# A change to a kernel

A Trainium2 kernel in raw Bass. Each change is traced through the code before it is run; then its result is given, and at the end why.

## The inputs

From the reference program:

~~~python
kernel_name = 'mk_gnn_resnorm_d2_gnn_r64_5e73b3'
~~~

The reference program's inputs, by name, type and shape:

~~~text
x: float32 [100000, 256]
src: int32 [25000]
dst: int32 [25000]
edge_attr_16: float32 [25000, 16]
edge_attr_4: float32 [25000, 4]
edge_weight: float32 [25000]
L1_gnn_W_up0: float32 [64, 64]
L1_gnn_W_up1: float32 [64, 64]
L1_gnn_M1: float32 [16, 64]
L1_gnn_M2: float32 [64, 64]
L1_gnn_M3: float32 [64, 64]
L1_gnn_M4: float32 [64, 256]
L1_gnn_W_lin0: float32 [64, 64]
L1_gnn_W_lin1: float32 [64, 64]
L1_gnn_Wsc0: float32 [64, 64]
L1_gnn_Wsc1: float32 [64, 64]
L1_gnn_Wc0: float32 [64, 5]
L1_gnn_Wc1: float32 [64, 4]
L1_gnn_WB0: float32 [64, 64]
L1_gnn_WB1: float32 [64, 64]
L1_gnn_gamma0: float32 [64]
L1_gnn_beta0: float32 [64]
L1_gnn_gamma1: float32 [64]
~~~

## The kernel

This version passes the check below. Parts that the changes do not touch are left out, as marked.

~~~python
from contextlib import ExitStack
import numpy as np
import concourse.bass as bass
import concourse.mybir as mybir
f32 = mybir.dt.float32
i32 = mybir.dt.int32
ALU = mybir.AluOpType
ACT = mybir.ActivationFunctionType
P = 128
D = 256
C = 64
TILES = 4
CHUNK = P * TILES
PAIR = 2 * P
# ... lines 15 to 25 left out
K_IDENT, K_DUP, K_LOW, K_HIGH, K_ONES, K_TRI, K_EYE2, K_PLANES = 0, 128, 256, 384, 512, 640, 768, 832
K_ROW127 = K_PLANES + 2 * D
K_ROW = K_ROW127 + P
# ... lines 29 to 32 left out
def tensors(nc, ctx, shapes):
    n_chunks, n_pairs = shapes["chunks"], shapes["pairs"]
    def sb(name, shape, dt=f32):
        return ctx.enter_context(nc.sbuf_tensor(name, shape, dt))
    t = Named()
    t.chunks, t.pairs, t.nodes = n_chunks, n_pairs, shapes["nodes"]
    t.const = sb("const", [P, K_ALL])
    t.matT = sb("matT", [P, 2, D])
    t.mix = sb("mix", [P, 2, D])
# ... lines 42 to 48 stand in the diff
    t.fold = sb("fold", [P, 2, D])
    t.eps = sb("eps", [P, 1])
    t.hidden = sb("hidden", [P, n_pairs, P])
    t.bd = sb("bd", [P, 8, P])
    t.m1 = sb("m1", [32, P])
    t.m23 = sb("m23", [P, 2, P])
# ... lines 55 to 60 left out
    t.dstf = sb("dstf", [P, 2 * n_pairs])
    t.last = sb("last", [P, 2 * n_pairs])
    t.put = sb("put", [P, 2 * n_pairs], i32)
    return t
def prepare(nc, d, t):
    n_pairs = t.pairs
    COLS = 2 * n_pairs
    with ExitStack() as ctx:
        def sb(name, shape, dt=f32):
            return ctx.enter_context(nc.sbuf_tensor(name, shape, dt))
        def ps(name, shape):
            return ctx.enter_context(nc.psum_tensor(name, shape, f32))
        def sem(name):
            return ctx.enter_context(nc.semaphore(name))
# ... lines 75 to 108 left out
        at = sb("at", [P, 4], i32)
# ... lines 110 to 115 left out
        with nc.Block() as block:
            @block.sync
            def _(sp):
                sp.dma_start(steps[:, :, :], d.steps).then_inc(s_steps, 16)
                sp.dma_start(t.const[:, :], d.const).then_inc(s_const, 16)
# ... lines 121 to 140 left out
            def _(pe):
# ... lines 142 to 160 left out
                nc.tensor.matmul(base[:, 0:1], t.const[:, K_TRI:K_TRI + P], run[:, COLS - 1:COLS],
                                 start=True, stop=True)
                nc.tensor.matmul(base[:, 1:2], t.const[:, K_ONES:K_ONES + P], run[:, COLS - 1:COLS],
# ... lines 164 to 172 left out
            def _(act):
# ... lines 174 to 176 left out
                nc.scalar.activation(trig[:, 0, :], mag[:, :], ACT.Sin, scale=-1.0, bias=half_pi[:, 0:1])\
                    .then_inc(s_trig, 1)
                def silus(p, u):
                    for n, out in enumerate((hid1[:, u % 2, :], hid2[:, u % 2, :], t.hidden[:, p, :])):
# ... lines 181 to 190 left out
            def _(v):
# ... lines 192 to 200 left out
                v.tensor_scalar(turns[:, :], turns[:, :], ROUND, None, ALU.subtract)
# ... lines 202 to 222 left out
                v.tensor_scalar(n_sets[:, :], cnt_f[:, :], ROUND, 1.0, ALU.subtract, ALU.max)
                v.drain().then_inc(s_recs, 1)
                v.wait_ge(s_edge, 112)
                v.tensor_copy(t.dstf[:, :], t.edge_idx[:, 1, :])
# ... lines 227 to 231 left out
                v.tensor_tensor(t.put[:, :], pos_f[:, :], t.dstf[:, :], ALU.add)
                v.drain()
            @block.gpsimd
            def _(pool):
# ... lines 236 to 240 left out
                with pool.Fori(0, COLS // 4) as it:
                    pool.wait_ge(s_put, it * 64 + 16)
                    pool.tensor_copy(at[:, :], pos[:, bass.ds(it * 4, 4)]).then_inc(s_at, 1)
                    pool.tensor_copy(moved[:, :, :], rec[:, bass.ds(it * 4, 4), :]).then_inc(s_at, 1)
                    pool.wait_ge(s_at, it * 2 + 2)
                    pool.sem_inc(s_prep, 1)
                    for c in range(4):
                        pool.indirect_dma_start(d.recs, bass.IndirectOffsetOnAxis(ap=at[:, c:c + 1], axis=0),
# ... lines 249 to 252 left out
def rotate(nc, d, t):
    with ExitStack() as ctx:
        def sb(name, shape, dt=f32):
            return ctx.enter_context(nc.sbuf_tensor(name, shape, dt))
        def sem(name):
            return ctx.enter_context(nc.semaphore(name))
# ... lines 259 to 267 left out
        add = sb("add", [P, 2, STEPS])
# ... lines 269 to 271 left out
        first = sb("first", [P, 1])
        at = sb("at_end", [P, 1], i32)
# ... lines 274 to 288 left out
        s_count, s_used, s_ends, s_mat, s_255, s_mapped, s_ij, s_done, s_tp, s_go = map(
            sem, ("s_count", "s_used", "s_ends", "s_mat", "s_255", "s_mapped", "s_ij", "s_mat_done", "s_tp_mat",
                  "s_go_set"))
        sets = d.recs[0:t.pairs * PAIR, :].rearrange("(s k) w -> s (k w)", k=STEPS)
        max_sets = t.pairs * PAIR // STEPS
        with nc.Block() as block:
# ... lines 295 to 304 left out
            def _(pe):
                pe.wait_ge(s_count, 16)
                n = pe.value_load(count[0:1, 0:1], min_val=1, max_val=max_sets)
                with pe.Fori(0, n) as s:
                    pe.wait_ge(s_ends, s + 1)
                    pe.sem_inc(s_go, 1)
                    g0 = pe.value_load(ends_i[0:1, 0:1], min_val=0, max_val=t.pairs * PAIR + max_sets)
# ... lines 312 to 329 left out
            def _(v):
# ... lines 331 to 343 left out
                kid = [t.const[:, K_ROW + b:K_ROW + b + 1] for b in range(2)]
                with v.Fori(0, n) as s:
                    v.wait_ge(s_loaded, s * 16 + 16)
                    v.tensor_tensor(wide[:, 1, 0:STEPS], ri, rj, ALU.max)
                    v.tensor_scalar(wide[:, 2, 0:STEPS], ri, float(D - 1), None, ALU.is_equal)
                    v.drain()
                    v.tensor_scalar(wide[:, 1, 0:STEPS], wide[:, 1, 0:STEPS], float(D), None, ALU.is_lt)
                    v.scalar_tensor_tensor(wide[:, 2, 0:STEPS], rj, float(D - 1), wide[:, 2, 0:STEPS],
                                           ALU.is_equal, ALU.max)
                    for b in range(2):
                        v.tensor_scalar(hit[:, b, :], ri, kid[b], None, ALU.is_equal)
                    v.drain()
                    v.tensor_tensor(wide[:, 0, 0:STEPS], wide[:, 1, 0:STEPS], wide[:, 2, 0:STEPS], ALU.max)
                    for b in range(2):
                        v.scalar_tensor_tensor(signed[:, b, :], rj, kid[b], hit[:, b, :], ALU.is_equal, ALU.subtract)
                    v.drain()
                    v.tensor_scalar(plain[:, :], wide[:, 0, 0:STEPS], -1.0, 1.0, ALU.mult, ALU.add)
                    for b in range(2):
                        v.scalar_tensor_tensor(hit[:, b, :], rj, kid[b], hit[:, b, :], ALU.is_equal, ALU.add)
                    v.tensor_tensor(left[:, :], wide[:, 0, :], t.const[:, K_DOWN:K_DOWN + STEPS + 1], ALU.mult)
                    v.reduce_sum(ends[:, 1:2], wide[:, 0, :], axis=mybir.AxisListType.X)
# ... lines 365 to 372 left out
                    for b in range(2):
                        v.scalar_tensor_tensor(coef[:, b, :], hit[:, b, :], 0.0, plain[:, :], ALU.is_equal, ALU.mult)
# ... lines 375 to 385 left out
                    g0 = v.value_load(ends_i[0:1, 0:1], min_val=0, max_val=t.pairs * PAIR + max_sets)
                    g1 = v.value_load(ends_i[0:1, 1:2], min_val=0, max_val=t.pairs * PAIR + max_sets)
                    with v.Fori(g0, g1) as g:
                        v.reduce_max(first[:, :], left[:, :], axis=mybir.AxisListType.X)
                        v.drain()
                        v.tensor_scalar(at[:, :], first[:, :], -1.0, float(STEPS + 1), ALU.mult, ALU.add)
                        v.scalar_tensor_tensor(left[:, :], left[:, :], first[:, 0:1], left[:, :], ALU.is_lt, ALU.mult)
                        v.drain()
                        k = v.value_load(at[0:1, 0:1], min_val=0, max_val=STEPS)
                        i_at, j_at, cos_at, sin_at = (recs[:, bass.ds(k, 1), w] for w in range(4))
                        rows = t.const[:, K_ROW:K_ROW + 2]
                        for ij in range(2):
                            v.tensor_scalar(is_ij[:, ij, :], rows, (i_at, j_at)[ij], None, ALU.is_equal)
                        v.tensor_scalar(clamped[:, :].unsqueeze(1), recs[:, bass.ds(k, 1), 0:2], float(D - 1), None,
                                        ALU.min)
                        v.drain()
                        for ij in range(2):
                            v.tensor_scalar(read[:, ij, :], rows, clamped[:, ij:ij + 1], None, ALU.is_equal)
                        v.scalar_tensor_tensor(only_i[:, :], is_ij[:, 1, :], 0.0, is_ij[:, 0, :],
                                               ALU.is_equal, ALU.mult)
                        v.tensor_scalar(part[:, 0, :], is_ij[:, 1, :], sin_at, None, ALU.mult)
                        v.drain()
                        for ij in range(2):
                            for b in range(2):
                                v.tensor_scalar(pick[:, ij, b, :], t.const[:, K_ONES:K_ONES + P],
# ... lines 411 to 415 left out
                        v.scalar_tensor_tensor(abc[:, 1, :], is_ij[:, 1, :], cos_at, part[:, 1, :], ALU.mult,
                                               ALU.subtract)
                        v.tensor_scalar(abc[:, 2, :], abc[:, 2, :], -1.0, 1.0, ALU.mult, ALU.add)
                        for b in range(2):
                            v.tensor_scalar(rest[:, b, :], mat[:, b, :], pmap[:, b, bass.ds(k, 1)], None, ALU.mult)
                        v.drain()
                        v.wait_ge(s_255, g + 1)
                        for b in range(2):
                            v.scalar_tensor_tensor(mat[:, b, :], row255[:, 0:D], qmap[:, b, bass.ds(k, 1)],
# ... lines 425 to 441 left out
def mix_matrix(nc, t):
    with ExitStack() as ctx:
# ... lines 444 to 447 left out
        with nc.Block() as block:
            @block.vector
            def _(v):
                for lb in range(2):
                    eye = t.const[:, K_PLANES + lb * D:K_PLANES + (lb + 1) * D]
                    v.tensor_tensor(t.mix[:, lb, 0:C], t.matT[:, lb, 0:C], eye[:, 0:C], ALU.add)
                    for x in range(3):
                        plane = slice(C * (1 + x), C * (2 + x))
                        v.tensor_tensor(t.mix[:, lb, plane], t.matT[:, lb, C + x:D:3], eye[:, plane], ALU.add)
                v.drain()
                v.reduce_sum(mean[:, :], t.mix[:, :, :], axis=mybir.AxisListType.X)
# ... lines 459 to 461 left out
                for lb in range(2):
                    v.tensor_scalar(t.mix[:, lb, :], t.mix[:, lb, :], mean[:, lb:lb + 1], None, ALU.subtract)\
# ... lines 464 to 468 left out
            def _(pe):
                pe.wait_ge(s_mix, 2)
                for cb in range(2):
                    for lb in range(2):
                        last = nc.tensor.transpose(tp[:, cb, lb * P:(lb + 1) * P],
                                                   t.mix[:, lb, cb * P:(cb + 1) * P],
                                                   t.const[:, K_IDENT:K_IDENT + P])
                last.then_inc(s_tp, 1)
def node_stats(nc, d, t):
    n = t.chunks
    SLOTS = 4
    rows = d.h.rearrange("(c i p) f -> c p i f", i=TILES, p=P)
    with ExitStack() as ctx:
        def sb(name, shape, dt=f32):
            return ctx.enter_context(nc.sbuf_tensor(name, shape, dt))
        def ps(name, shape):
            return ctx.enter_context(nc.psum_tensor(name, shape, f32))
        def sem(name):
            return ctx.enter_context(nc.semaphore(name))
# ... lines 488 to 501 left out
        s_y, s_ss, s_std, s_r, s_h, s_gram, s_ones = map(
            sem, ("s_y", "s_ss", "s_std", "s_r", "s_h", "s_gram", "s_ones"))
        with nc.Block() as block:
            @block.sync
            def _(sp):
                for c in range(SLOTS):
                    sp.dma_start(xT[:, c], d.xT[c]).then_inc(s_x[c], 16)
                def turn(c, u, load=True):
# ... lines 510 to 513 left out
                    sp.dma_start(rows[c], h[:, u, :, 1:1 + D]).then_inc(s_hout[u], 16)
# ... lines 515 to 522 left out
            def _(pe):
# ... lines 524 to 532 left out
                def gram(c, u, start=False, stop=False):
                    pe.wait_ge(s_h, c + 1)
                    for i in range(TILES):
                        nc.tensor.matmul(gram_a[:, 0:1 + P], h[:, u, i, 1:1 + P], h[:, u, i, 0:1 + P],
                                         start=start and i == 0, stop=stop and i == TILES - 1)
                        last = nc.tensor.matmul(gram_b[:, 0:P], h[:, u, i, 1 + P:1 + D], h[:, u, i, 1 + P:1 + D],
                                                start=start and i == 0, stop=stop and i == TILES - 1)
                    last.then_inc(s_gram, 1)
                pe.wait_ge(s_ones, 1)
                for c in range(SLOTS):
                    products(c, c, 0, c >= 2)
                    if c >= 2:
                        gram(c - 2, c - 2, start=c == 2)
                with pe.Fori(1, n // SLOTS) as it:
                    for u in range(SLOTS):
                        products(it * SLOTS + u, u, it)
                        gram(it * SLOTS + u - 2, (u - 2) % SLOTS)
                gram(n - 2, (n - 2) % SLOTS)
                gram(n - 1, (n - 1) % SLOTS, stop=True)
            @block.scalar
            def _(act):
                def turn(c, u):
                    for i in range(TILES):
                        act.wait_ge(s_y, c * TILES + i // 2 * 2 + 2)
                        nc.scalar.activation(squares[:, i, :], y[:, u % 2, i, :], ACT.Square,
                                             accum_out=ss[:, u, i:i + 1]).then_inc(s_ss, 1)
                    act.wait_ge(s_ss, c * TILES + TILES)
                    nc.scalar.activation(std[:, u, :], ss[:, u, :], ACT.Sqrt, scale=1 / D, bias=t.eps[:, 0:1])\
# ... lines 561 to 565 left out
            def _(v):
                v.memset(h[:, :, :, 0:1], 1.0).then_inc(s_ones, 1)
                def turn(c, u):
# ... lines 569 to 578 left out
                    v.scalar_tensor_tensor(t.rstd1[:, bass.ds(c * TILES, TILES)], corr[:, u, :], 1.5, inv[:, u, :],
                                           ALU.add, ALU.mult).then_inc(s_r, 1)
                    v.wait_ge(s_r, c * 5 + 5)
                    for i in range(TILES):
                        last = v.tensor_scalar(h[:, u, i, 1:1 + D], y[:, u % 2, i, :],
                                               t.rstd1[:, bass.ds(c * TILES + i, 1)], None, ALU.mult)
# ... lines 585 to 593 left out
                v.tensor_copy(t.gram[:, 0:1 + P], gram_a[:, 0:1 + P])
                v.tensor_copy(t.gram[:, 1 + P:1 + 2 * P], gram_b[:, 0:P])
                v.drain()
def edges(nc, d, t):
    n = t.pairs
    with ExitStack() as ctx:
        def sb(name, shape, dt=f32):
            return ctx.enter_context(nc.sbuf_tensor(name, shape, dt))
        def ps(name, shape):
            return ctx.enter_context(nc.psum_tensor(name, shape, f32))
# ... lines 604 to 610 stand in the diff
        hsT = sb("hsT", [P, 2, 2, P])
        hdT = sb("hdT", [P, 2, 2, P])
        lhid = sb("lhid", [P, 2, P])
        tpw = sb("tpw", [P, 2, 4, C])
        xs0 = sb("xs0", [P, 2, C])
        dx = sb("dx", [P, 2, 3, C])
        dot = sb("dot", [P, 2, C])
        ma = sb("ma", [P, 2, C])
        mb = sb("mb", [P, 2, C])
        pp = sb("pp", [P, 2, C])
        qq = sb("qq", [P, 2, C])
        mp = sb("mp", [P, 2, 3, C])
# ... lines 623 to 628 stand in the diff
        linT = sb("linT", [P, 4, P])
        sq = sb("sq", [P, 3, P])
        aff = sb("aff", [P, 2, P])
        vv = sb("vv", [P, P])
# ... lines 633 to 641 stand in the diff
        p_up = ps("p_up", [P, 2, 4, C])
        p_sum = ps("p_sum", [P, 4, P])
        p_lin = ps("p_lin", [P, 4, P])
        p_o = ps("p_o", [P, 2, D])
        p_carry = ps("p_carry", [P, 512])
        p_stat = ps("p_stat", [P, 512])
        s_hs = [sem(f"s_hs{i}") for i in range(2)]
        s_hd = [sem(f"s_hd{i}") for i in range(2)]
        s_row = [sem(f"s_row{i}") for i in range(2)]
# ... lines 651 to 660 stand in the diff
        def staged(eng, stages):
            lags = [lag for lag, _ in stages]
            low, high = min(lags), max(lags)
            first = high + 2 + (high % 2)
            end = (n - (-low if low < 0 else 0)) // 2 * 2
            def turn(p, u):
                for lag, stage in stages:
                    if not isinstance(p, int) or 0 <= p - lag < n:
                        stage(p - lag, (u - lag) % 2)
            for p in range(min(low, 0), first):
                turn(p, p % 2)
            with eng.Fori(first // 2, end // 2) as it:
                for u in range(2):
                    turn(it * 2 + u, u)
            for p in range(end, n + high):
                turn(p, p % 2)
        def before(p, k=1):
            return not isinstance(p, int) or p >= k
        def of_slot(p, u, per=16):
            return (p // 2 + 1) * per if isinstance(p, int) else (p - u) * (per // 2) + per
        with nc.Block() as block:
            @block.sync
            def _(sp):
# ... lines 684 to 694 stand in the diff
                staged(sp, [(0, rows_in), (3, hd_out), (5, o_out)])
                for u in range(2):
                    sp.wait_ge(s_oout[u], n // 2 * 16)
                    sp.wait_ge(s_hdout[u], n // 2 * 16)
            @block.gpsimd
            def _(pool):
                bound = pool.to_reg(t.chunks * CHUNK - 1)
                def senders(p, u):
                    if before(p, 2):
                        pool.wait_ge(q.ths, p - 1)
                    pool.tensor_copy(at_s[:, u, :], t.edge_idx[:, 0, bass.ds(p * 2, 2)]).then_inc(q.ats, 1)
                    pool.wait_ge(q.ats, p + 1)
                    pool.sem_inc(q.go, 1)
                    for j in range(2):
                        pool.indirect_dma_start(
                            hs[:, u, j, :], None, d.h, bass.IndirectOffsetOnAxis(ap=at_s[:, u, j:j + 1], axis=0),
                            bounds_check=bound, oob_is_err=False).then_inc(s_hs[u], 16)
                def receivers(p, u):
# ... lines 713 to 726 stand in the diff
                    pe.wait_ge(s_hs[u], of_slot(p, u, 32))
                    if before(p, 4):
                        pe.wait_ge(q.hdT, p - 3)
                    for j in range(2):
                        for b in range(2):
                            last = nc.tensor.transpose(p_t[:, j, b, :], hs[:, u, j, b * P:(b + 1) * P], ident)
# ... lines 733 to 738 stand in the diff
                        own = eq0[:, u, 0:P] if j == 0 else eq1[:, u, :]
                        for x in range(4):
                            last = nc.tensor.matmul(p_sum[j * C:(j + 1) * C, x, :], msg[:, u, j, x, :], own,
                                                    start=True, stop=j == 0)
                            if j == 1:
                                last = nc.tensor.matmul(p_sum[C:2 * C, x, :], msg[:, u, 0, x, :],
                                                        eq0[:, u, P:PAIR], start=False, stop=True)
                    last.then_inc(q.psum, 1)
                def receivers_T(p, u):
                    pe.wait_ge(s_hd[u], of_slot(p, u, 32))
# ... lines 749 to 755 stand in the diff
                    if before(p):
                        pe.wait_ge(q.m, p)
                    for j in range(2):
                        for b in range(2):
                            last = nc.tensor.matmul(p_up[:, j, 2 * b:2 * b + 2, :], hsT[:, j, b, :],
                                                    t.bd[:, UP + b, :], start=True, stop=True)
                    last.then_inc(q.up, 1)
                def weights(p, u):
                    pe.wait_ge(q.lhid, p + 1)
                    if before(p):
                        pe.wait_ge(q.tpw, p)
                    for j in range(2):
                        last = nc.tensor.matmul(p_tpw[:, j, :, :], lhid[:, j, :],
                                                t.m4[:, :], start=True, stop=True)
                    last.then_inc(q.ptpw, 1)
                def lin(p, u):
                    pe.wait_ge(q.sum, p + 1)
                    if before(p):
                        pe.wait_ge(q.lin, p)
                    nc.tensor.matmul(p_lin[:, 0, :], t.bd[:, LIN, :], sumT[:, u, 0, :], start=True, stop=True)
                    nc.tensor.matmul(p_lin[:, 1:4, :], t.bd[:, LIN + 1, :], sumT[:, u, 1:4, :],
                                     start=True, stop=True).then_inc(q.plin, 1)
                    nc.tensor.matmul(p_carry[:, 0:4], t.const[:, K_DUP:K_DUP + P], sumT[:, u, :, P - 1],
                                     start=True, stop=True).then_inc(q.carry, 1)
                def self_part(p, u):
                    pe.wait_ge(q.hdT, p + 1)
                    if before(p):
                        pe.wait_ge(q.osb, p)
                    for j in range(2):
                        for b in range(2):
# ... lines 786 to 811 stand in the diff
                def hidden(p, u):
                    if before(p):
                        act.wait_ge(q.ptpw, p)
                    for j in range(2):
                        half = slice(j * C, (j + 1) * C)
                        last = nc.scalar.activation(lhid[half, j:j + 1, :], t.hidden[half, bass.ds(p, 1), :], ACT.Copy)
                    last.then_inc(q.lhid, 1)
                def senders_out(p, u):
                    act.wait_ge(q.ths, p + 1)
                    if before(p):
                        act.wait_ge(q.up, p)
                    nc.scalar.activation(hsT[:, :, :, :], p_t[:, :, :, :], ACT.Copy).then_inc(q.hsT, 1)
                def weights_out(p, u):
                    act.wait_ge(q.ptpw, p + 1)
                    if before(p):
                        act.wait_ge(q.m, p)
                    nc.scalar.activation(tpw[:, :, :, :], p_tpw[:, :, :, :], ACT.Copy).then_inc(q.tpw, 1)
# ... lines 829 to 835 stand in the diff
                    if before(p):
                        act.wait_ge(q.bas, p)
                    nc.scalar.activation(linT[:, :, :], p_lin[:, :, :], ACT.Copy)
                    nc.scalar.activation(sq[:, :, :], p_lin[:, 1:4, :], ACT.Square)
                    for k in range(2):
# ... lines 841 to 879 stand in the diff
                    shx = sh[:, :, 1:4].unsqueeze(3).broadcast_to((P, 2, 3, C))
                    k = 12 * p if isinstance(p, int) else p * 12
                    v.wait_ge(q.up, p + 1)
                    if before(p):
                        v.wait_ge(q.msg, p)
                    v.tensor_tensor(xs0[:, :, :], p_up[:, :, 0, :], sh0, ALU.mult)
                    v.tensor_tensor(dx[:, :, :, :], p_up[:, :, 1:4, :], shx, ALU.mult)
                    v.wait_ge(q.tpw, p + 1)
                    v.tensor_tensor(pp[:, :, :], p_up[:, :, 0, :], tpw[:, :, 1, :], ALU.mult)
                    v.tensor_tensor(qq[:, :, :], tpw[:, :, 2, :], sh0, ALU.mult)
                    v.drain()
                    v.tensor_tensor(dot[:, :, :], dx[:, :, 0, :], dx[:, :, 1, :], ALU.add)
                    v.tensor_tensor(ma[:, :, :], tpw[:, :, 0, :], xs0[:, :, :], ALU.mult)
# ... lines 893 to 897 left out
                    if before(p, 2):
                        v.wait_ge(q.psum, p - 1)
                    v.tensor_tensor(msg[:, u, :, 1:4, :], mp[:, :, :, :], mq[:, :, :, :], ALU.add)
                    v.drain()
                    v.tensor_tensor(mb[:, :, :], tpw[:, :, 3, :], dot[:, :, :], ALU.mult).then_inc(q.m, 1)
                    v.drain()
                    v.tensor_tensor(msg[:, u, :, 0, :], ma[:, :, :], mb[:, :, :], ALU.add).then_inc(q.msg, 1)
                def carried(p, u):
                    v.wait_ge(q.psum, p + 1)
                    if before(p):
                        v.wait_ge(q.carry, p)
                        for x in range(4):
                            last = v.scalar_tensor_tensor(sumT[:, u, x, :], ind[:, u, :], p_carry[:, x:x + 1],
# ... lines 911 to 913 left out
                    last.then_inc(q.sum, 1)
                def basis(p, u):
                    A0, c4, w3, c0, w0, c2 = linT[:, 0, :], *(t.wc[:, k:k + 1] for k in (4, 5, 6, 7, 8))
                    v.wait_ge(q.lin, p + 1)
                    v.tensor_tensor(vv[:, :], sq[:, 0, :], sq[:, 1, :], ALU.add)
# ... lines 919 to 921 left out
                    v.tensor_tensor(vv[:, :], vv[:, :], sq[:, 2, :], ALU.add)
# ... lines 923 to 926 left out
                    v.scalar_tensor_tensor(pb[:, :], pb[:, :], c0, A0, ALU.add, ALU.mult)
                    if before(p, 2):
                        v.wait_ge(q.o, p - 1)
                    v.scalar_tensor_tensor(basT[:, u, 1:4, :], pg[:, :].unsqueeze(1).broadcast_to((P, 3, P)), w0,
                                           linT[:, 1:4, :], ALU.add, ALU.mult)
                    v.drain()
# ... lines 933 to 942 stand in the diff
    with ExitStack() as ctx:
# ... lines 944 to 952 stand in the diff
        inv = sb("ninv", [P, 2, C])
        cor = sb("ncor", [P, 2, C])
        m1 = sb("nm1", [P, 1])
        fm = sb("fm", [P, 2, D])
        fmean = sb("fmean", [P, 2])
        ta = ctx.enter_context(nc.psum_tensor("ta", [P, 512], f32))
        rows = ctx.enter_context(nc.psum_tensor("rows", [P, 512], f32))
        pf = ctx.enter_context(nc.psum_tensor("pf", [P, 2, D], f32))
        s_g, s_t, s_v, s_rows, s_var, s_sd, s_f, s_pf = (
# ... lines 962 to 989 stand in the diff
                v.tensor_scalar(r[:, 2, :], rows[:, 2 * C:3 * C], 1 / nodes, None, ALU.mult)
                v.drain()
                v.tensor_tensor(mom[:, 0, :], r[:, 2, :], r[:, 2, :], ALU.mult)
                v.drain()
                v.tensor_tensor(mom[:, 0, :], r[:, 0, :], mom[:, 0, :], ALU.subtract)
                v.drain()
# ... lines 996 to 1006 left out
                v.tensor_tensor(t.scale[:, 0:C], inv[:, 0, :], t.gb[:, 0, :], ALU.mult)
                for x in range(3):
                    v.tensor_tensor(t.scale[:, (1 + x) * C:(2 + x) * C], inv[:, 1, :], t.gb[:, 2, :], ALU.mult)
# ... lines 1010 to 1012 left out
                v.tensor_tensor(mom[:, 1, :], r[:, 2, :], t.scale[:, 0:C], ALU.mult)
                for b in range(2):
                    v.tensor_tensor(fm[:, b, b * P:(b + 1) * P], t.bd[:, 2 + b, :], t.scale[:, b * P:(b + 1) * P],
                                    ALU.mult)
                v.drain()
                v.tensor_tensor(t.shift[:, 0:C], t.gb[:, 1, :], mom[:, 1, :], ALU.subtract)
                for b in range(2):
                    v.tensor_tensor(fm[:, b, b * P:(b + 1) * P], fm[:, b, b * P:(b + 1) * P],
                                    t.const[:, K_IDENT:K_IDENT + P], ALU.add)
                v.drain()
                v.reduce_sum(m1[:, :], t.shift[:, 0:C], axis=mybir.AxisListType.X)
                v.reduce_sum(fmean[:, :], fm[:, :, :], axis=mybir.AxisListType.X)
# ... lines 1025 to 1028 left out
                v.tensor_scalar(t.shift_c[:, :], t.shift[:, :], m1[:, 0:1], None, ALU.subtract)
                for b in range(2):
                    last = v.tensor_scalar(fm[:, b, :], fm[:, b, :], fmean[:, b:b + 1], None, ALU.subtract)
# ... lines 1032 to 1034 left out
                v.drain()
            @block.tensor
            def _(pe):
                pe.wait_ge(s_g, 1)
                for b in range(2):
                    last = nc.tensor.matmul(ta[:, b * C:(b + 1) * C], gm[:, b, :], t.wstk[:, b, :],
# ... lines 1041 to 1050 stand in the diff
                        last = nc.tensor.matmul(pf[:, lb, :], t.mixT[:, cb, lb * P:(lb + 1) * P], fm[:, cb, :],
                                                start=cb == 0, stop=cb == 1)
                last.then_inc(s_pf, 1)
            @block.scalar
            def _(act):
                act.wait_ge(s_var, 1)
                nc.scalar.activation(std[:, :, :], r[:, 0:2, :], ACT.Sqrt).then_inc(s_sd, 1)
def node_outputs(nc, d, t):
    n = t.chunks
    SLOTS = 4
    rows = d.out.rearrange("(c i p) f -> c p i f", i=TILES, p=P)
    with ExitStack() as ctx:
        def sb(name, shape, dt=f32):
            return ctx.enter_context(nc.sbuf_tensor(name, shape, dt))
        def sem(name):
            return ctx.enter_context(nc.semaphore(name))
# ... lines 1067 to 1080 left out
        s_zp, s_z, s_ss, s_std, s_r, s_res = map(sem, ("s2_zp", "s2_z", "s2_ss", "s2_std", "s2_r", "s2_res"))
        with nc.Block() as block:
# ... lines 1083 to 1093 left out
            def _(pool):
                def store(c, u):
                    pool.wait_ge(s_res, c + 1)
                    pool.dma_start(rows[c], res[:, u]).then_inc(s_out[u], 16)
# ... lines 1098 to 1119 left out
            def _(act):
                def turn(c, u):
                    act.wait_ge(s_z, c + 1)
                    for i in range(TILES):
                        nc.scalar.activation(squares[:, i, :], z[:, u, i, :], ACT.Square,
                                             accum_out=ss[:, u, i:i + 1]).then_inc(s_ss, 1)
                    act.wait_ge(s_ss, c * TILES + TILES)
                    nc.scalar.activation(std[:, u, :], ss[:, u, :], ACT.Sqrt, scale=1 / D, bias=t.eps[:, 0:1])\
# ... lines 1128 to 1132 left out
            def _(v):
                def scaled(c, u):
                    v.wait_ge(s_zp, c + 1)
                    for i in range(TILES):
                        last = v.scalar_tensor_tensor(z[:, u, i, :], zp[:, u, i, :],
                                                      t.rstd1[:, bass.ds(c * TILES + i, 1)], t.shift_c[:, :],
# ... lines 1139 to 1171 left out
def receiver_outputs(nc, d, t):
    n = t.pairs
    with ExitStack() as ctx:
        def sb(name, shape, dt=f32):
            return ctx.enter_context(nc.sbuf_tensor(name, shape, dt))
        def sem(name):
            return ctx.enter_context(nc.semaphore(name))
        hd = sb("hd2", [P, 2, 2, D])
# ... lines 1180 to 1182 left out
        at = sb("at3", [P, 2, 2], i32)
# ... lines 1184 to 1190 left out
        s_z, s_mv, s_std, s_res, s_so, s_go = map(sem, ("s3_z", "s3_mv", "s3_std", "s3_res", "s3_so", "s3_go"))
        scale = t.scale[:, :].unsqueeze(1).broadcast_to((P, 2, D))
        shift = t.shift[:, :].unsqueeze(1).broadcast_to((P, 2, D))
        with nc.Block() as block:
            @block.sync
            def _(sp):
                def load(p, u):
                    sp.dma_start(hd[:, u], d.hd[p]).then_inc(s_in[u], 16)
# ... lines 1199 to 1206 left out
            def _(pool):
                bound = pool.to_reg(t.chunks * CHUNK - 1)
                def put(p, u):
                    pool.wait_ge(s_res, p + 1)
                    pool.tensor_copy(at[:, u, :], t.put[:, bass.ds(p * 2, 2)]).then_inc(s_so, 1)
                    pool.wait_ge(s_so, p + 1)
                    pool.sem_inc(s_go, 1)
                    for j in range(2):
                        pool.indirect_dma_start(
                            d.out, bass.IndirectOffsetOnAxis(ap=at[:, u, j:j + 1], axis=0),
# ... lines 1217 to 1232 left out
            def _(v):
                def turn(p, u, warm=True, it=None):
                    v.wait_ge(s_in[u], (it + 1) * 32 if it is not None else 32)
                    v.tensor_tensor(z[:, u], o[:, u], scale, ALU.mult)
                    v.drain()
                    v.tensor_tensor(z[:, u], z[:, u], hd[:, u], ALU.add).then_inc(s_z, 1)
# ... lines 1239 to 1252 left out
                    for j in range(2):
                        last = v.tensor_scalar(res[:, u, j, :], z[:, u, j, :], mv[:, u, j, 0:1], inv[:, j:j + 1],
                                               ALU.subtract, ALU.mult)
# ... lines 1256 to 1273 left out
def arrays_of(inputs):
# ... lines 1275 to 1278 left out
    pairs = -(-n_edges // (PAIR * 2)) * 2
    e = pairs * PAIR
# ... lines 1281 to 1309 left out
    part, low = np.arange(P), np.arange(P) < C
# ... lines 1311 to 1341 left out
def declare(nc, arrays, shapes):
    def given(name):
        a = arrays[name]
        return nc.dram_tensor(f"in_{name}", a.shape, mybir.dt.from_np(a.dtype), kind="ExternalInput").ap()
    d = Named()
    d.xT, d.steps, d.rbf, d.const = given("xT"), given("steps"), given("rbf"), given("const")
# ... lines 1348 to 1353 left out
    d.hd = nc.dram_tensor("hd_scratch", (shapes["pairs"], P, 2, D), f32, kind="Internal").ap()
# ... lines 1355 to 1368 left out
~~~

## The check

Each version is built for the chip and then run in the instruction-level simulator with its race detector on. The run must end, and the outputs must be finite and agree with the reference within bounds. A version can fail by a data race, a semaphore race, a deadlock, NaN or inf, wrong values, a read of memory that it has not written, or a refusal by the build. The simulator fills memory that was never written with NaN and refuses most reads of bytes that still belong to an earlier tile.

## Change 1, to the kernel above

~~~diff
--- before.py
+++ after.py
@@ -42,7 +42,7 @@
     t.mixT = sb("mixT", [P, 2, D])
     t.rstd1 = sb("rstd1", [P, n_chunks * TILES])
     t.gram = sb("gram", [P, 1 + 2 * P])
-    t.edge_sums = sb("edge_sums", [P, 6])
+    t.edge_sums = sb("edge_sums", [1, 3 * C])
     t.scale = sb("scale", [P, D])
     t.shift = sb("shift", [P, D])
     t.shift_c = sb("shift_c", [P, D])
@@ -604,7 +604,8 @@
         def sem(name):
             return ctx.enter_context(nc.semaphore(name))
         hs = sb("hs", [P, 2, 2, D])
-        hd = sb("hd", [P, 2, 2, D])
+        hd = sb("hd", [P, 2, 2, 1 + D])
+        marked = sb("marked", [P, 2, 1 + D])
         rowd = sb("rowd", [P, 2, 1 + PAIR], i32)
         at_s = sb("at_s", [P, 2, 2], i32)
         at_d = sb("at_d", [P, 2, 2], i32)
@@ -623,6 +624,7 @@
         mq = sb("mq", [P, 2, 3, C])
         msg = sb("msg", [P, 2, 2, 4, C])
         eq0 = sb("eq0", [P, 2, PAIR])
+        own = sb("own", [P, 2, 2])
         eq1 = sb("eq1", [P, 2, P])
         ind = sb("ind", [P, 2, P])
         sumT = sb("sumT", [P, 2, 4, P])
@@ -633,9 +635,7 @@
         pb = sb("pb", [P, P])
         pg = sb("pg", [P, P])
         basT = sb("basT", [P, 2, 4, P])
-        w_sb = sb("w_sb", [P, 2, D])
         o_sb = sb("o_sb", [P, 2, 2, D])
-        sqw = sb("sqw", [P, 2, D])
         sqo = sb("sqo", [P, 2, D])
         p_t = ps("p_t", [P, 2, 2, P])
         p_tpw = ps("p_tpw", [P, 2, 4, C])
@@ -651,10 +651,10 @@
         s_oout = [sem(f"s_oout{i}") for i in range(2)]
         s_hdout = [sem(f"s_hdout{i}") for i in range(2)]
         q = Named()
-        (q.ths, q.hsT, q.thd, q.hdT, q.lhid, q.ptpw, q.tpw, q.up, q.m, q.msg, q.eq, q.psum, q.carry, q.sum,
-         q.plin, q.lin, q.bas, q.w, q.wsb, q.o, q.osb, q.sq, q.stat, q.ats, q.atd, q.clear, q.go) = map(
+        (q.ths, q.hsT, q.thd, q.hdT, q.lhid, q.ptpw, q.tpw, q.up, q.m, q.msg, q.eq, q.own, q.ind, q.psum, q.carry, q.sum,
+         q.plin, q.lin, q.bas, q.self, q.marked, q.o, q.osb, q.sq, q.stat, q.ats, q.atd, q.clear, q.go) = map(
             sem, ("s_ths", "s_hsT", "s_thd", "s_hdT", "s_lhid", "s_ptpw", "s_tpw", "s_up", "s_m", "s_msg",
-                  "s_eq", "s_psum", "s_carry", "s_sum", "s_plin", "s_lin", "s_bas", "s_w", "s_wsb", "s_o",
+                  "s_eq", "s_own", "s_ind", "s_psum", "s_carry", "s_sum", "s_plin", "s_lin", "s_bas", "s_self", "s_marked", "s_o",
                   "s_osb", "s_sq", "s_stat", "s_ats", "s_atd", "s_clear", "s_go"))
         ident = t.const[:, K_IDENT:K_IDENT + P]
         UP, SELF, LIN, WB = 0, 2, 4, 6
@@ -684,11 +684,12 @@
                 def rows_in(p, u):
                     if before(p, 2):
                         sp.wait_ge(q.eq, p - 1)
+                        sp.wait_ge(q.ind, p - 1)
                     sp.dma_start(rowd[:, u, :], d.dst_row[bass.ds(p * PAIR, 1 + PAIR)].partition_broadcast(P))\
                         .then_inc(s_row[u], 16)
                 def hd_out(p, u):
                     sp.wait_ge(s_hd[u], of_slot(p, u, 32))
-                    sp.dma_start(d.hd[p], hd[:, u]).then_inc(s_hdout[u], 16)
+                    sp.dma_start(d.hd[p], hd[:, u, :, 1:1 + D]).then_inc(s_hdout[u], 16)
                 def o_out(p, u):
                     sp.wait_ge(q.osb, p + 1)
                     sp.dma_start(d.o[p], o_sb[:, u]).then_inc(s_oout[u], 16)
@@ -713,14 +714,24 @@
                     if before(p, 2):
                         pool.wait_ge(q.thd, p - 1)
                         pool.wait_ge(s_hdout[u], of_slot(p - 2, u))
+                        pool.wait_ge(q.self, p - 1)
                     pool.tensor_copy(at_d[:, u, :], t.edge_idx[:, 1, bass.ds(p * 2, 2)]).then_inc(q.atd, 1)
                     pool.wait_ge(q.atd, p + 1)
                     pool.sem_inc(q.go, 1)
                     for j in range(2):
                         pool.indirect_dma_start(
-                            hd[:, u, j, :], None, d.h, bass.IndirectOffsetOnAxis(ap=at_d[:, u, j:j + 1], axis=0),
+                            hd[:, u, j, 1:1 + D], None, d.h, bass.IndirectOffsetOnAxis(ap=at_d[:, u, j:j + 1], axis=0),
                             bounds_check=bound, oob_is_err=False).then_inc(s_hd[u], 16)
-                staged(pool, [(0, senders), (2, receivers)])
+                def masks(p, u):
+                    if before(p, 2):
+                        pool.wait_ge(q.psum, p - 1)
+                    pool.tensor_copy(own[:, u, :], t.dstf[:, bass.ds(p * 2, 2)]).then_inc(q.own, 1)
+                    pool.wait_ge(q.own, p + 1)
+                    pool.wait_ge(s_row[u], of_slot(p, u))
+                    pool.tensor_scalar(eq0[:, u, :], rowd[:, u, 1:1 + PAIR], own[:, u, 0:1], None, ALU.is_equal)
+                    pool.tensor_scalar(eq1[:, u, :], rowd[:, u, 1 + P:1 + PAIR], own[:, u, 1:2], None, ALU.is_equal)\
+                        .then_inc(q.eq, 1)
+                staged(pool, [(0, senders), (1, masks), (2, receivers)])
             @block.tensor
             def _(pe):
                 def senders_T(p, u):
@@ -733,6 +744,7 @@
                     last.then_inc(q.ths, 1)
                 def sums(p, u):
                     pe.wait_ge(q.msg, p + 1)
+                    pe.wait_ge(q.eq, p + 1)
                     if before(p):
                         pe.wait_ge(q.sum, p)
                     for j in range(2):
@@ -749,7 +761,7 @@
                     pe.wait_ge(q.hsT, p + 4 if not isinstance(p, int) else min(p + 4, n))
                     for j in range(2):
                         for b in range(2):
-                            last = nc.tensor.transpose(p_t[:, j, b, :], hd[:, u, j, b * P:(b + 1) * P], ident)
+                            last = nc.tensor.transpose(p_t[:, j, b, :], hd[:, u, j, 1 + b * P:1 + (b + 1) * P], ident)
                     last.then_inc(q.thd, 1)
                 def up(p, u):
                     pe.wait_ge(q.hsT, p + 1)
@@ -786,26 +798,34 @@
                             last = nc.tensor.matmul(p_o[:, j, b * P:(b + 1) * P], hdT[:, j, b, :],
                                                     t.bd[:, SELF + b, :], start=j == 0 and b == 0, stop=False,
                                                     skip_group_check=True)
-                    last.then_inc(q.w, 1)
+                    last.then_inc(q.self, 1)
                 def basis_part(p, u):
                     pe.wait_ge(q.bas, p + 1)
-                    pe.wait_ge(q.wsb, p + 1)
                     for x in range(4):
                         last = nc.tensor.matmul(p_o[:, :, x * C:(x + 1) * C], basT[:, u, x, :],
                                                 t.bd[:, WB + min(x, 1), :], start=False, stop=x == 3,
                                                 skip_group_check=True)
                     last.then_inc(q.o, 1)
+                def gram(p, u):
+                    pe.wait_ge(q.marked, p + 1)
+                    for j in range(2):
+                        first = isinstance(p, int) and p == 0 and j == 0
+                        for b in range(2):
+                            of = hd[:, u, j, 1 + b * P:1 + (b + 1) * P]
+                            nc.tensor.matmul(p_stat[:, b * P:(b + 1) * P], of, marked[:, j, 1 + b * P:1 + (b + 1) * P],
+                                             start=first and b == 0, stop=False, skip_group_check=True)
+                        nc.tensor.matmul(p_stat[:, D:D + 1], hd[:, u, j, 1:1 + P], marked[:, j, 0:1],
+                                         start=False, stop=False, skip_group_check=True)
                 def stat(p, u):
-                    pe.wait_ge(q.sq, 2 * p + 2)
-                    for j in range(2):
-                        mark = t.last[:, bass.ds(p * 2 + j, 1)]
-                        for k, of in enumerate((sqo[:, j, 0:P], sqo[:, j, P:D], sqw[:, j, 0:P], sqw[:, j, P:D],
-                                                o_sb[:, u, j, 0:P], w_sb[:, j, 0:P])):
-                            first = isinstance(p, int) and p == 0 and j == 0 and k == 0
-                            last = nc.tensor.matmul(p_stat[:, k:k + 1], of, mark, start=first, stop=False,
+                    pe.wait_ge(q.sq, p + 1)
+                    for j in range(2):
+                        for at, of in ((0, sqo[:, j, 0:C]), (1, sqo[:, j, C:2 * C]), (1, sqo[:, j, 2 * C:3 * C]),
+                                       (1, sqo[:, j, 3 * C:D]), (2, o_sb[:, u, j, 0:C])):
+                            last = nc.tensor.matmul(p_stat[0:1, D + 1 + at * C:D + 1 + (at + 1) * C],
+                                                    marked[:, j, 0:1], of, start=False, stop=False,
                                                     skip_group_check=True)
                     last.then_inc(q.stat, 1)
-                staged(pe, [(3, lin), (5, stat), (4, self_part), (1, up), (1, weights), (0, senders_T), (2, sums),
+                staged(pe, [(3, lin), (5, stat), (4, gram), (4, self_part), (1, up), (1, weights), (0, senders_T), (2, sums),
                             (3, receivers_T), (4, basis_part)])
             @block.scalar
             def _(act):
@@ -829,7 +849,7 @@
                 def receivers_out(p, u):
                     act.wait_ge(q.thd, p + 1)
                     if before(p):
-                        act.wait_ge(q.w, p)
+                        act.wait_ge(q.self, p)
                     nc.scalar.activation(hdT[:, :, :, :], p_t[:, :, :, :], ACT.Copy).then_inc(q.hdT, 1)
                 def lin_out(p, u):
                     act.wait_ge(q.plin, p + 1)
@@ -841,39 +861,35 @@
                         last = nc.scalar.activation(aff[:, k, :], p_lin[:, 0, :], ACT.Identity,
                                                     scale=t.wc[:, k:k + 1], bias=t.wc[:, 2 + k:3 + k])
                     last.then_inc(q.lin, 1)
-                def self_out(p, u):
-                    act.wait_ge(q.w, p + 1)
+                def mark(p, u):
+                    act.wait_ge(s_hd[u], of_slot(p, u, 32))
                     if before(p):
                         act.wait_ge(q.stat, p)
-                    nc.scalar.activation(w_sb[:, :, :], p_o[:, :, :], ACT.Copy).then_inc(q.wsb, 1)
-                    act.wait_ge(q.wsb, p + 1)
-                    nc.scalar.activation(sqw[:, :, :], w_sb[:, :, :], ACT.Square).then_inc(q.sq, 1)
+                    for j in range(2):
+                        last = nc.scalar.activation(marked[:, j, :], hd[:, u, j, :], ACT.Copy,
+                                                    scale=t.last[:, bass.ds(p * 2 + j, 1)])
+                    last.then_inc(q.marked, 1)
                 def out_out(p, u):
                     act.wait_ge(q.o, p + 1)
                     if before(p, 2):
                         act.wait_ge(s_oout[u], of_slot(p - 2, u))
-                        act.wait_ge(q.stat, p - 1)
+                    if before(p):
+                        act.wait_ge(q.stat, p)
                     nc.scalar.activation(o_sb[:, u, :, :], p_o[:, :, :], ACT.Copy).then_inc(q.osb, 1)
                     act.wait_ge(q.osb, p + 1)
                     nc.scalar.activation(sqo[:, :, :], o_sb[:, u, :, :], ACT.Square).then_inc(q.sq, 1)
                 act.wait_ge(q.clear, 1)
-                staged(act, [(3, lin_out), (4, self_out), (1, weights_out), (0, hidden), (0, senders_out),
+                staged(act, [(3, lin_out), (4, mark), (1, weights_out), (0, hidden), (0, senders_out),
                              (3, receivers_out), (4, out_out)])
             @block.vector
             def _(v):
-                def masks(p, u):
+                def continued(p, u):
                     v.wait_ge(s_row[u], of_slot(p, u))
-                    if before(p, 2):
-                        v.wait_ge(q.psum, p - 1)
-                    v.tensor_scalar(eq0[:, u, :], rowd[:, u, 1:1 + PAIR], t.dstf[:, bass.ds(p * 2, 1)], None,
-                                    ALU.is_equal)
-                    v.tensor_scalar(eq1[:, u, :], rowd[:, u, 1 + P:1 + PAIR], t.dstf[:, bass.ds(p * 2 + 1, 1)],
-                                    None, ALU.is_equal)
                     for j in range(2):
                         half = slice(j * C, (j + 1) * C)
                         last = v.tensor_scalar(ind[half, u, :], rowd[half, u, 1 + j * P:1 + (j + 1) * P],
                                                rowd[half, u, 0:1], None, ALU.is_equal)
-                    last.then_inc(q.eq, 1)
+                    last.then_inc(q.ind, 1)
                 def message(p, u):
                     sh = t.edge_sh[:, bass.ds(p * 2, 2), :]
                     sh0 = sh[:, :, 0:1].broadcast_to((P, 2, C))
@@ -933,10 +949,13 @@
                     v.scalar_tensor_tensor(basT[:, u, 0, :], vv[:, :], c2, pb[:, :], ALU.mult, ALU.add)\
                         .then_inc(q.bas, 1)
                     v.drain()
+                v.memset(hd[:, :, :, 0:1], 1.0)
                 v.memset(lhid[:, :, :], 0.0).then_inc(q.clear, 1)
-                staged(v, [(1, masks), (1, message), (2, carried), (3, basis)])
+                staged(v, [(1, continued), (1, message), (2, carried), (3, basis)])
                 v.wait_ge(q.stat, n)
-                v.tensor_copy(t.edge_sums[:, :], p_stat[:, 0:6])
+                v.tensor_tensor(t.gram[:, 0:1], t.gram[:, 0:1], p_stat[:, D:D + 1], ALU.subtract)
+                v.tensor_tensor(t.gram[:, 1:1 + D], t.gram[:, 1:1 + D], p_stat[:, 0:D], ALU.subtract)
+                v.tensor_copy(t.edge_sums[:, :], p_stat[0:1, D + 1:D + 1 + 3 * C])
                 v.drain()
 def norms(nc, t):
     nodes = float(t.nodes)
@@ -944,9 +963,7 @@
         def sb(name, shape, dt=f32):
             return ctx.enter_context(nc.sbuf_tensor(name, shape, dt))
         gm = sb("gm", [P, 2, P])
-        es = sb("es", [P, 3])
         va = sb("va", [P, 3, C])
-        extra = sb("extra", [P, 3, C])
         r = sb("r", [P, 3, C])
         mom = sb("mom", [P, 2, C])
         std = sb("nstd", [P, 2, C])
@@ -962,28 +979,21 @@
             ctx.enter_context(nc.semaphore(x)) for x in
             ("s_g", "s_t", "s_v", "s_rows", "s_var", "s_sd", "s_f", "s_pf"))
         low, high, ones = (t.const[:, k:k + P] for k in (K_LOW, K_HIGH, K_ONES))
-        eye2 = t.const[:, K_EYE2:K_EYE2 + C]
         with nc.Block() as block:
             @block.vector
             def _(v):
                 v.memset(gm[:, :, :], 0.0)
-                v.tensor_tensor(es[:, 0:2], t.edge_sums[:, 0:2], t.edge_sums[:, 2:4], ALU.subtract)
-                v.tensor_tensor(es[:, 2:3], t.edge_sums[:, 4:5], t.edge_sums[:, 5:6], ALU.subtract)
                 v.drain()
                 for b in range(2):
                     for j in range(2):
                         part = slice(j * C, (j + 1) * C)
                         at = 1 + b * P + j * C
                         last = v.tensor_copy(gm[part, b, part], t.gram[part, at:at + C])
-                for k in range(3):
-                    last = v.tensor_scalar(extra[:, k, :], eye2, es[:, k:k + 1], None, ALU.mult)
                 last = v.tensor_scalar(va[:, 2, :], t.wstk[:, 0, :], t.gram[:, 0:1], None, ALU.mult)
                 last.then_inc(s_g, 1)
                 v.wait_ge(s_t, 1)
                 v.tensor_tensor(va[:, 0:2, :], t.wstk[:, :, :], ta[:, 0:2 * C].rearrange("p (b c) -> p b c", b=2),
-                                ALU.mult)
-                v.drain()
-                v.tensor_tensor(va[:, :, :], va[:, :, :], extra[:, :, :], ALU.add).then_inc(s_v, 1)
+                                ALU.mult).then_inc(s_v, 1)
                 v.wait_ge(s_rows, 1)
                 v.tensor_scalar(r[:, 0, :], rows[:, 0:C], 1 / nodes, None, ALU.mult)
                 v.tensor_scalar(r[:, 1, :], rows[:, C:2 * C], 1 / (3 * nodes), EPS, ALU.mult, ALU.add)
@@ -1041,10 +1051,13 @@
                                             start=True, stop=True)
                 last.then_inc(s_t, 1)
                 pe.wait_ge(s_v, 1)
-                nc.tensor.matmul(rows[:, 0:C], low, va[:, 0, :], start=True, stop=True)
-                nc.tensor.matmul(rows[:, C:2 * C], high, va[:, 0, :], start=True, stop=False)
-                nc.tensor.matmul(rows[:, C:2 * C], ones, va[:, 1, :], start=False, stop=True)
-                nc.tensor.matmul(rows[:, 2 * C:3 * C], low, va[:, 2, :], start=True, stop=True).then_inc(s_rows, 1)
+                nc.tensor.matmul(rows[:, 0:3 * C], t.const[0:1, K_ONES:K_ONES + P], t.edge_sums[:, :],
+                                 start=True, stop=False, skip_group_check=True)
+                nc.tensor.matmul(rows[:, 0:C], low, va[:, 0, :], start=False, stop=False, skip_group_check=True)
+                nc.tensor.matmul(rows[:, C:2 * C], high, va[:, 0, :], start=False, stop=False, skip_group_check=True)
+                nc.tensor.matmul(rows[:, C:2 * C], ones, va[:, 1, :], start=False, stop=False, skip_group_check=True)
+                nc.tensor.matmul(rows[:, 2 * C:3 * C], low, va[:, 2, :], start=False, stop=True,
+                                 skip_group_check=True).then_inc(s_rows, 1)
                 pe.wait_ge(s_f, 1)
                 for lb in range(2):
                     for cb in range(2):
~~~

### Trace

1. Hunks in order.
- `t.edge_sums`: [P, 6] becomes [1, 3*C].
- `hd` grows to [P,2,2,1+D]; `marked` [P,2,1+D] and `own` [P,2,2] are new; `w_sb` and `sqw` go.
- Semaphores: `q.own`, `q.ind`, `q.self`, `q.marked` arrive; `q.w`, `q.wsb` go.
- SP: `rows_in` also waits `q.ind`; `hd_out` sends columns 1:1+D.
- Pool: `receivers` adds a `q.self` wait and writes columns 1:1+D; `masks` moves here.
- PE: `sums` adds a `q.eq` wait; transposes shift by one column; `self_part` increments `q.self`; `basis_part` loses `q.wsb`; `gram` is new; `stat` is rewritten; both use bank `p_stat`.
- ACT: `mark` replaces `self_out`; `out_out` changes its stat wait.
- DVE: `continued` replaces `masks`; `hd` column 0 is memset; the end updates `t.gram` and `t.edge_sums`.
- `norms`: `es`, `extra`, `eye2` go; `rows` is one accumulation with a K=1 matmul.

2. Space. `marked` adds 2056 bytes, `own` 16, `hd` 16, `edge_sums` 744 more. `w_sb` and `sqw` return 2048 each. The edges phase uses less than before. PSUM stays at eight one-bank tensors.

3. Column 0 of `hd`. Writer: `v.memset(hd[:, :, :, 0:1], 1.0)`. First reader: ACT in `mark`, as input `hd[:, u, j, :]`. Is there an edge? ACT starts with `act.wait_ge(q.clear, 1)`, and that increment is on the `lhid` memset issued after the `hd` memset. The Trainium skill says VectorE is strict FIFO and that each op waits for the pipe to empty, so the second completion covers the first. The gathers write only 1:1+D, so their bytes never meet column 0. No read of unwritten bytes here.

4. `hd` slot reuse. Pair 2 gathers into slot 0 after `q.thd` >= 1, `s_hdout[0]` >= 16 and `q.self` >= 1. Readers of pair 0 are the transposes, the store, `mark(0)` and `gram(0)`. On PE, `(4, gram)` stands before `(4, self_part)`, so the `q.self` increment follows the matmuls of `gram(0)`, which the skill says complete in program order; `gram(0)` waited `q.marked` >= 1, so `mark(0)` was done. The same chain puts ACT's wait on `s_hd[0]` at 32 before increments 33 to 64, so this added waiter cannot meet pair 2's counts.

5. `marked` has one slot. `mark(p)` waits `q.stat` >= p, which `stat(p-1)` raises; `stat(p-1)` runs in PE turn p+4 and `gram(p-1)` in p+3. Both readers are finished. In PE turn 5, `stat(0)` stands before `gram(1)`, and `mark(1)` waits `q.stat` >= 1, so `stat(0)` sees pair 0's marks.

6. `sqo` and `o_sb`. The removed `self_out` carried a `q.stat` >= p wait; `out_out` now has `if before(p): act.wait_ge(q.stat, p)`. `q.sq` rises once per pair (previously twice), and `stat` waits p+1. `stat(n-1)` waits n, which the last `out_out` reaches.

7. `p_o`. The ACT read in `self_out` and the `q.wsb` wait leave together. `self_part(p)` waits `q.osb` >= p, after `out_out(p-1)` has read the bank; `basis_part(p)` follows on PE, and ACT reads after `q.o`. ACT and PE never overlap on that bank.

8. Masks on Pool. For pair 0: `own` is copied, `q.own` >= 1 and `s_row[0]` >= 16 are waited, then `eq0` and `eq1` are written from SBUF only. `q.eq` is on `eq1`; each Q7 is FIFO and completion joins all eight, so `eq0` is covered too. For pair 2, `q.psum` >= 1 frees `eq0`, `eq1` and `own`. PE reads after `pe.wait_ge(q.eq, p + 1)`. `rowd` has two readers now, and `rows_in` waits `q.eq` and `q.ind`, each at p-1.

9. `ind`. `continued` lost its `q.psum` wait. The only shown reader is `carried`, on DVE as well: `carried(p-2)` is in turn p, `continued(p)` in turn p+1. The drains of `message` stand between the write and `carried(p)`. That removed wait protected only `eq0` and `eq1`.

10. Can the new waits form a cycle? Pool turn p+2 holds `receivers(p)`, waiting for `self_part(p-2)` in PE turn p+2. Before it there: `lin(p-1)`, `stat(p-3)`, `gram(p-2)`. `gram(p-2)` needs `mark(p-2)` in ACT turn p+2, which needs `stat(p-3)`, ahead of it on PE, and the gather of Pool turn p. `lin(p-1)` needs `carried(p-1)`, hence `sums(p-1)` in PE turn p+1, hence `masks(p-1)` in Pool turn p. `stat(p-3)` needs `out_out(p-3)` from ACT turn p+1. Every edge goes back in turn or in order, also in the integer prologue and epilogue.

11. `p_stat` bits. `gram(0)` in PE turn 4 issues the only `start=True` (j=0, b=0); it clears the whole bank over 128 partitions. Columns 128:256 and 256 then overwrite on first touch and add for j=1. `stat(0)` in turn 5 writes partition 0, columns 257:449, with clear bits; 449 is below 512. The M=1 output sets bits for the quadrant, but partitions 1 to 31 of those columns are never read. The three writes with `at` = 1 sum the three vector planes.

12. End of the phase. `v.wait_ge(q.stat, n)` follows all grams. `t.gram` column 0 is the feature sum (`h` column 0 is one), 1:129 the first block, 129:257 the second; `p_stat[:, D]` and `p_stat[:, 0:D]` match. Each `tensor_tensor` has one PSUM input.

13. `norms`. The ones row [1,128] against `edge_sums` [1,192] gives [128,192] with `start=True`, setting those bits; the later four matmuls add. Sections are scalar squares, vector squares, scalar sums, matching `low va0`, `high va0 + ones va1`, `low va2`. `va[:, 2]` precedes `s_g`; `va[:, 0:2]` raises `s_v`. Subtracting the marked gram replaces the old minus `sqw` and minus `w_sb`, since the self product is the same linear map.

14. Legality of `ACT.Copy` with `scale=t.last[:, bass.ds(p * 2 + j, 1)]`. The skill lets ACTIVATE take a per-partition scale, and a plain multiply runs on this engine. A register-held offset in an ACT scale is new among the printed lines; DVE already takes such scalars (`t.rstd1`). No printed rule refuses it, though the builder's view stays untested.

15. Weighing. No unordered access, cycle or miscounted sum appears. The riskiest new accesses are `marked` and the `hd` slot; `act.wait_ge(q.stat, p)` and `pool.wait_ge(q.self, p - 1)` close them. The remaining doubt is the build's view of the dynamic scale. The version is expected to pass.

Verdict before the run: it passes the check (chance of passing: 80 in 100).

### Result

The version passed the check.

## Why change 1 passed

A near version failed with a data race:

~~~text
RaceCondition: Serialization hazard (Pool instruction with Q7 core 4 reading SBUF partitions 64-79 then Pool instruction with Q7 core 0 reading SBUF partitions 64-79): the earlier instruction is Pool instruction #309 and engine Pool is only synchronized with Pool instructions through #304 when the current instruction issues; two Q7 cores both reading, or both writing, the same 16 SBUF partitions at the same time can corrupt data and hang the Pool engine (seen on trn2 hardware). Make the Pool engine wait for the earlier instruction's completion before it issues the current one.
Earlier instruction:
[cut]
~~~

From that version to this one (the hunks that bear on the fault; 2 others are left out):

~~~diff
--- before.py
+++ after.py
@@ -684,4 +685,5 @@
                     if before(p, 2):
                         sp.wait_ge(q.eq, p - 1)
+                        sp.wait_ge(q.ind, p - 1)
                     sp.dma_start(rowd[:, u, :], d.dst_row[bass.ds(p * PAIR, 1 + PAIR)].partition_broadcast(P))\
                         .then_inc(s_row[u], 16)
@@ -722,16 +724,12 @@
                             bounds_check=bound, oob_is_err=False).then_inc(s_hd[u], 16)
                 def masks(p, u):
-                    pool.wait_ge(s_row[u], of_slot(p, u))
                     if before(p, 2):
                         pool.wait_ge(q.psum, p - 1)
-                    pool.tensor_scalar(eq0[:, u, :], rowd[:, u, 1:1 + PAIR], t.dstf[:, bass.ds(p * 2, 1)], None,
-                                    ALU.is_equal)
-                    pool.tensor_scalar(eq1[:, u, :], rowd[:, u, 1 + P:1 + PAIR], t.dstf[:, bass.ds(p * 2 + 1, 1)],
-                                    None, ALU.is_equal)
-                    for j in range(2):
-                        half = slice(j * C, (j + 1) * C)
-                        last = pool.tensor_scalar(ind[half, u, :], rowd[half, u, 1 + j * P:1 + (j + 1) * P],
-                                               rowd[half, u, 0:1], None, ALU.is_equal)
-                    last.then_inc(q.eq, 1)
+                    pool.tensor_copy(own[:, u, :], t.dstf[:, bass.ds(p * 2, 2)]).then_inc(q.own, 1)
+                    pool.wait_ge(q.own, p + 1)
+                    pool.wait_ge(s_row[u], of_slot(p, u))
+                    pool.tensor_scalar(eq0[:, u, :], rowd[:, u, 1:1 + PAIR], own[:, u, 0:1], None, ALU.is_equal)
+                    pool.tensor_scalar(eq1[:, u, :], rowd[:, u, 1 + P:1 + PAIR], own[:, u, 1:2], None, ALU.is_equal)\
+                        .then_inc(q.eq, 1)
                 staged(pool, [(0, senders), (1, masks), (2, receivers)])
             @block.tensor
@@ -747,4 +745,5 @@
                 def sums(p, u):
                     pe.wait_ge(q.msg, p + 1)
+                    pe.wait_ge(q.eq, p + 1)
                     if before(p):
                         pe.wait_ge(q.sum, p)
@@ -885,4 +884,11 @@
             @block.vector
             def _(v):
+                def continued(p, u):
+                    v.wait_ge(s_row[u], of_slot(p, u))
+                    for j in range(2):
+                        half = slice(j * C, (j + 1) * C)
+                        last = v.tensor_scalar(ind[half, u, :], rowd[half, u, 1 + j * P:1 + (j + 1) * P],
+                                               rowd[half, u, 0:1], None, ALU.is_equal)
+                    last.then_inc(q.ind, 1)
                 def message(p, u):
                     sh = t.edge_sh[:, bass.ds(p * 2, 2), :]
@@ -946,5 +952,5 @@
                 v.memset(hd[:, :, :, 0:1], 1.0)
                 v.memset(lhid[:, :, :], 0.0).then_inc(q.clear, 1)
-                staged(v, [(1, message), (2, carried), (3, basis)])
+                staged(v, [(1, continued), (1, message), (2, carried), (3, basis)])
                 v.wait_ge(q.stat, n)
                 v.tensor_tensor(t.gram[:, 0:1], t.gram[:, 0:1], p_stat[:, D:D + 1], ALU.subtract)
~~~

The change moves the mask compares to Pool, and this is where it could most easily have broken. The message gives the rule: two Q7 cores both reading, or both writing, the same 16 SBUF partitions at once is a hazard unless Pool waits in between. Cores are counted from an operand's start partition.

The near version's Pool `masks` ended with `pool.tensor_scalar(ind[half, u, :], rowd[half, u, ...` for both halves. In the half starting at partition 64, core 0 reads partitions 64-79. In an instruction starting at partition 0, core 4 reads those same partitions. The message reports exactly this pair: core 4, then core 0, on 64-79. The earlier one is likely the `eq0` or `eq1` compare, since the first half covers only 64 partitions, hence cores 0 to 3. No wait stood between them.

In this version the two `ind` compares are in `continued` on the Vector engine. The printed Pool compares, `eq0`, `eq1` and the copy to `own`, all start at partition 0 and cover 128, so each core stays on its own 16. The moved signals are re-paired: `sp.wait_ge(q.ind, p - 1)` guards `rowd`, and `pe.wait_ge(q.eq, p + 1)` guards the masks.

The trace in hindsight. The forecast was right. Steps 8 and 9 came nearest to deciding it, but step 8 settled only slot reuse and completion. It never compared start partitions of neighbouring Pool instructions, so the real risk was closed by where the change puts the `ind` compares, not by the trace.

Step 3 overreaches in its reason, "each op waits for the pipe to empty". The Trainium skill says that a next Vector op that is not held starts earlier, and calls the DRAIN "not a data-visibility fence". The pass shows the checker accepts the order; on a chip that stays not run.

Recounted and holding: 744 and 2056 bytes, semaphore counts of 32 per pair, columns 257:449, turns in steps 5 and 10.

Step 14's doubt, a register-held scale, is settled for the build and the simulator. Step 9 names only the shown reader of `ind`, so it rests on the left-out lines holding no other.

To carry over. When moving compares to Pool, list the start partitions of neighbouring Pool instructions: one starting at 64 beside one that starts at 0 and reaches past 64 puts different Q7 cores on the same partitions and, where both read or both write them, needs a completion wait or an explicit drain between them.
